# A change to a kernel

A Trainium2 kernel in raw Bass. Each change is traced through the code before it is run; then its result is given, and at the end why.

## The inputs

From the reference program:

~~~python
kernel_name = 'mk_recurrent_d1_jaxref_r4_e008f3'
_drawn_inputs = setup_inputs
def setup_inputs(seed: int=0):
    np.random.seed(seed)
    _w = jnp.asarray
    def _L0_attn_setup():
        import jax, jax.numpy as jnp
        import numpy as np
        D_MODEL = 256
        N_STATE = 256
        def _ssm_scan(A, B_x):
            a = jnp.broadcast_to(A, B_x.shape)
            def combine(c1, c2):
                a1, b1 = c1
                a2, b2 = c2
                return (a1 * a2, a2 * b1 + b2)
            _, h = jax.lax.associative_scan(combine, (a, B_x), axis=1)
            return h
        key = jax.random.key(seed)
        k_x, k_A, k_Bw, k_Bb, k_Cw, k_Cb = jax.random.split(key, 6)
        x = jax.random.normal(k_x, (8, 512, D_MODEL), dtype=jnp.float32)
        log_A = jax.random.normal(k_A, (N_STATE,), dtype=jnp.float32) * 0.1 - 1.0
        bnd_B = 1.0 / np.sqrt(D_MODEL)
        B_w = jax.random.uniform(k_Bw, (N_STATE, D_MODEL), minval=-bnd_B, maxval=bnd_B, dtype=jnp.float32)
        B_b = jax.random.uniform(k_Bb, (N_STATE,), minval=-bnd_B, maxval=bnd_B, dtype=jnp.float32)
        bnd_C = 1.0 / np.sqrt(N_STATE)
        C_w = jax.random.uniform(k_Cw, (D_MODEL, N_STATE), minval=-bnd_C, maxval=bnd_C, dtype=jnp.float32)
        C_b = jax.random.uniform(k_Cb, (D_MODEL,), minval=-bnd_C, maxval=bnd_C, dtype=jnp.float32)
        return {'x': x, 'log_A': log_A, 'B_w': B_w, 'B_b': B_b, 'C_w': C_w, 'C_b': C_b}
    _L0_attn_in = _L0_attn_setup()
    def _L0_ffn_setup():
        import jax, jax.numpy as jnp
        import numpy as np
        B, S, H, I, E, TOP_K = (1, 512, 256, 512, 8, 2)
        key = jax.random.key(seed)
        ks = jax.random.split(key, 6)
        x = jax.random.normal(ks[0], (B, S, H), dtype=jnp.float32)
        Wr = jax.random.normal(ks[1], (H, E), dtype=jnp.float32) * (1.0 / np.sqrt(H))
        br = jnp.zeros((E,), dtype=jnp.float32)
        W1 = jax.random.normal(ks[2], (E, H, I), dtype=jnp.float32) * (1.0 / np.sqrt(H))
        W3 = jax.random.normal(ks[3], (E, H, I), dtype=jnp.float32) * (1.0 / np.sqrt(H))
        W2 = jax.random.normal(ks[4], (E, I, H), dtype=jnp.float32) * (1.0 / np.sqrt(I))
        return {'x': x, 'Wr': Wr, 'br': br, 'W1': W1, 'W3': W3, 'W2': W2}
    _L0_ffn_in = _L0_ffn_setup()
    _d = {'L0_attn_x': _L0_attn_in['x'], 'L0_attn_log_A': _L0_attn_in['log_A'], 'L0_attn_B_w': _L0_attn_in['B_w'], 'L0_attn_B_b': _L0_attn_in['B_b'], 'L0_attn_C_w': _L0_attn_in['C_w'], 'L0_attn_C_b': _L0_attn_in['C_b'], 'L0_ffn_Wr': _L0_ffn_in['Wr'], 'L0_ffn_br': _L0_ffn_in['br'], 'L0_ffn_W1': _L0_ffn_in['W1'], 'L0_ffn_W3': _L0_ffn_in['W3'], 'L0_ffn_W2': _L0_ffn_in['W2']}
    _x0 = _d['L0_attn_x']
    _d['L0_attn_x'] = jax.random.normal(jax.random.fold_in(jax.random.key(seed), 1), (8, 1024, 256), dtype=_x0.dtype)
    del _x0
    return _d
def setup_inputs(seed=0):
    import zlib
    import numpy as np
    out = dict(_drawn_inputs(seed))
    spreads = {'L0_ffn_br': (0.0, 0.293)}
    factors = {'L0_attn_log_A': 64.0, 'L0_attn_B_b': 8.0, 'L0_attn_C_b': 6.491}
    for name, (base, spread) in spreads.items():
        noise = np.random.default_rng([zlib.crc32(name.encode()), seed]).standard_normal(out[name].shape)
        drawn = base * np.exp(spread * noise) if base else spread * noise
        out[name] = jnp.asarray(drawn.astype(out[name].dtype))
    for name, factor in factors.items():
        out[name] = (out[name] * factor).astype(out[name].dtype)
    return out
~~~

## The kernel

This version passes the check below. Parts that the changes do not touch are left out, as marked.

~~~python
from contextlib import ExitStack, contextmanager
import concourse.bass as bass
from concourse import mybir
P = 128
BATCH, SEQ, D = 8, 1024, 256
E, I = 8, 512
N_STATE = 256
EPS = 1e-5
T = BATCH * SEQ
TILES = T // P
CT = 4
CHUNKS = TILES // CT
CW = CT * P
KD = D // P
ROW = D + 2
KI = I // P
KN = N_STATE // P
TW = 2 * P
EXP_TILES = 2 * T // TW + E - 1
SLOT_TILES = EXP_TILES * TW // P
SLOTS = SLOT_TILES * P
PAIRS = 2 * TILES
W_COLS = 2 * KD * I + KI * D
W3_AT, W2_AT = KD * I, 2 * KD * I
W_PARTS = ((0, KD * I), (W3_AT, KD * I), (W2_AT, KI * D))
LO_AT = W2_AT
LN_GROUPS = ((0, 2), (2, 4), (4, 8), (8, 12), (12, 14), (14, 16))
LN_GROUP = [n for n, (a, b) in enumerate(LN_GROUPS) for c in range(a, b)]
XN_HOME = CHUNKS - 2
# ... lines 30 to 42 stand in the diff
        yield n * step + start
def build(nc, x, log_A, B_w, B_b, C_w, C_b, Wr, br, W1, W3, W2, out):
    f32, f32r, bf16, i32 = mybir.dt.float32, mybir.dt.float32r, mybir.dt.bfloat16, mybir.dt.int32
    ALU, ACT, AX = mybir.AluOpType, mybir.ActivationFunctionType, mybir.AxisListType
    x_v = x.rearrange("b (j p) d -> p (b j) d", p=P)
    out_v = out.rearrange("b (j p) d -> p (b j) d", p=P)
    xn_rows = nc.dram_tensor("xn_rows", [T + TW, ROW], f32).ap()
    xn_v = xn_rows[0:T, 0:D].rearrange("(j p) d -> p j d", p=P)
    weights_v = xn_rows[0:T, D:ROW].rearrange("(j p) k -> p j k", p=P)
    y_rows = nc.dram_tensor("y_rows", [T + TW, D], f32).ap()
    y_v = y_rows[0:T, :].rearrange("(j p) d -> p j d", p=P)
    ctx = ExitStack()
    with ctx:
        def sb(name, shape, dt, where=ctx):
            return where.enter_context(nc.sbuf_tensor(name, shape, dt))
        def sem(name):
            return ctx.enter_context(nc.semaphore(name))
        x_sb = sb("x_sb", [P, TILES, D], f32)
        h_sb = sb("h_sb", [P, BATCH * KN * SEQ], f32)
        ident = sb("ident", [P, P], f32)
        token_idx = sb("token_idx", [P, SLOT_TILES], i32)
        choice_of = sb("choice_of", [P, SLOT_TILES], f32)
        new_expert = sb("new_expert", [P, EXP_TILES], i32)
        weights = sb("weights", [P, TILES, 2], f32)
        A_sb = sb("A_sb", [P, KN], f32)
        Bb_sb = sb("Bb_sb", [P, KN], f32)
        with ExitStack() as head:
            xnT = sb("xnT", [P, CHUNKS, KD, CW], f32, head)
            scratch = sb("scratch", [P, 2 * CT * D], f32, head)
            BwT = sb("BwT", [P, KD, N_STATE], f32, head)
            Wr_sb = sb("Wr_sb", [P, KD, E], f32, head)
            Wr_q = sb("Wr_q", [P, KD, Q], f32, head)
            stats = sb("stats", [P, 4, CT, 6], f32, head)
            meanvar = sb("meanvar", [P, CHUNKS, CT, 2], f32, head)
            rstd = sb("rstd", [P, CHUNKS, CT], f32, head)
# ... lines 78 to 86 stand in the diff
            xg = sb("xg", [P, XG_RING, 2, ROW], f32, mid)
            xh = sb("xh", [P, KD * TW], f32r, mid)
            xl = sb("xl", [P, KD * TW], f32r, mid)
            hbuf = sb("hbuf", [P, KI * TW], f32, mid)
            hh = sb("hh", [P, 2, KI * TW], f32r, mid)
            hl = sb("hl", [P, 2, KI * TW], f32r, mid)
            y_sb = sb("y_sb", [P, Y_RING, 2, D], f32, mid)
            y_low = sb("y_low", [P, 2, D], f32, mid)
            w_slot = sb("w_slot", [P, SLOT_TILES], f32, mid)
        with ExitStack() as tail:
            Cw_raw = sb("Cw_raw", [P, KD, N_STATE], f32, tail)
            Cb_raw = sb("Cb_raw", [P, D], f32, tail)
            CwT = sb("CwT", [P, KN * D], f32, tail)
            Cb_rows = sb("Cb_rows", [P, 2 * D], f32r, tail)
            Cb_hi = sb("Cb_hi", [P, D], f32r, tail)
            pick = sb("pick", [P, P], f32r, tail)
            pad_to_weights = sb("pad_to_weights", [P, W_COLS - 2 * KN * D - 4 * D - P], f32, tail)
            yy = sb("yy", [P, CHUNKS, CT * D], f32, tail)
        del pad_to_weights
# ... lines 106 to 112 stand in the diff
            at = cursor[0]
            cursor[0] += cols
            assert cursor[0] <= BATCH * KN * SEQ
            v = h_sb[:, at:at + cols]
            return v if dt == f32 else v.bitcast(dt)
        Bw_raw = xnT[:, CHUNKS - 1, 0, :].rearrange("p (k d) -> p k d", k=KN)
# ... lines 119 to 141 stand in the diff
        bank = [ctx.enter_context(nc.psum_tensor(f"bank{n}", [P, 512], f32)) for n in range(8)]
        ps_logitsT, ps_logits = bank[6], (bank[4], bank[5], bank[7], bank[6])
        ps_rank, ps_count = bank[5], bank[6]
        ps_edges, ps_hist, ps_cum, ps_val = bank[7], bank[5], bank[6], bank[7]
        ps_gate, ps_up, ps_xT, ps_y = (bank[0], bank[1]), (bank[2], bank[3]), bank[4], (bank[5], bank[7])
        x_loaded = [sem(f"x_loaded{c}") for c in range(CHUNKS)]
        small_loaded = sem("small_loaded")
        bw_loaded = sem("bw_loaded")
        xn_stored = [sem(f"xn_stored{b}") for b in range(BATCH)]
        consts_ready = sem("consts_ready")
        pool_step = sem("pool_step")
        A_ready = sem("A_ready")
        BwT_psum, BwT_ready = sem("BwT_psum"), sem("BwT_ready")
        stats_ready, meanvar_ready, root_ready, rstd_ready = sem("stats_ready"), sem("meanvar_ready"), sem("root_ready"), sem("rstd_ready")
        xn_dve_ready, xn_pool_ready, xn_act_ready = sem("xn_dve_ready"), sem("xn_pool_ready"), sem("xn_act_ready")
        xnT_psum, xnT_ready, router_done = sem("xnT_psum"), sem("xnT_ready"), sem("router_done")
        Wr_ready, logitsT_ready, logits_psum = sem("Wr_ready"), sem("logitsT_ready"), sem("logits_psum")
# ... lines 159 to 168 stand in the diff
        raw_loaded = [sem(f"raw_loaded{n}") for n in (1, 3, 2)]
        w_high = [sem(f"w_high{n}") for n in (1, 3, 2)]
        w_low = [sem(f"w_low{n}") for n in (1, 3, 2)]
        xg_loaded = [sem(f"xg_loaded{q}") for q in range(XG_RING)]
        xT_psum, xh_ready, xl_ready = sem("xT_psum"), sem("xh_ready"), sem("xl_ready")
# ... lines 174 to 180 stand in the diff
        CwT_ready, Cb_hi_ready, Cb_ready = sem("CwT_ready"), sem("Cb_hi_ready"), sem("Cb_ready")
        y_loaded = [sem(f"y_loaded{c}") for c in range(CHUNKS)]
        s_psum = sem("s_psum")
        g_ready, u_ready, out_ready = sem("g_ready"), sem("u_ready"), sem("out_ready")
        out_stored = sem("out_stored")
        def h_half(g0, q):
            return h_sb[:, bass.ds(g0 * SEQ, KN * SEQ)].rearrange("p (m s) -> p m s", m=KN)[:, :, q * CW:(q + 1) * CW]
        def wait_apart(eng, semaphore, value):
            eng.wait_ge(semaphore, value)
            eng.sem_inc(waits_passed, 1)
        def w_part(n, low):
            at, cols = W_PARTS[n]
            if n == 2:
                return W_sb[:, 2 * at:2 * (at + cols)].rearrange("p (k s d) -> p k s d", k=KI, s=2)[:, :, low, :]
            return W_sb[:, low * LO_AT + at:low * LO_AT + at + cols]
        def raw_part(n):
            at, cols = W_PARTS[n]
            return raw[:, at:at + cols].rearrange("p (k d) -> p k d", k=KI) if n == 2 else raw[:, at:at + cols]
        block = ctx.enter_context(nc.Block())
        @block.sync
        def _(eng):
# ... lines 202 to 207 left out
            for c in range(CHUNKS):
                wait_xn(c)
                eng.dma_start(xn_v[:, c * CT:(c + 1) * CT, :], xn_of(c)).then_inc(xn_stored[c // 2], 16)
            W_v = (W1.rearrange("e (k p) i -> p e k i", p=P), W3.rearrange("e (k p) i -> p e k i", p=P),
                   W2.rearrange("e (k p) d -> p e k d", p=P))
            def zero_rows():
                eng.wait_ge(zeros_ready, 1)
                for n in range(ZERO_PARTS):
                    j = TILES // ZERO_PARTS
                    eng.dma_start(y_v[:, n * j:(n + 1) * j, :], zeros[:, 0:D].unsqueeze(1).broadcast_to([P, j, D])).then_inc(rows_zeroed, 16)
                for rows in (xn_rows, y_rows):
# ... lines 219 to 233 stand in the diff
            for row in CB_ROWS:
                eng.dma_start(Cb_raw[row:row + 1, :], C_b.rearrange("(a n) -> a n", a=1)).then_inc(c_loaded, 16)
            eng.wait_ge(tile_done, EXP_TILES)
            for q in range(Y_RING):
                eng.wait_ge(y_stored[q], 32 * len(range(q, EXP_TILES, Y_RING)))
# ... lines 239 to 243 left out
            for n in range(2):
                at = (CHUNKS - 1) * CT + n * CT // 2
                eng.wait_ge(out_ready, 2 * CHUNKS - 1 + n)
                eng.dma_start(out_v[:, at:at + CT // 2, :], x_sb[:, at:at + CT // 2, :]).then_inc(out_stored, 16)
            eng.wait_ge(out_stored, 16 * (CHUNKS + 1))
        @block.gpsimd
        def _(eng):
            done = [0]
            def link(ins):
                done[0] += 1
                ins.then_inc(pool_step, 1)
                eng.wait_ge(pool_step, done[0])
            for m in (ident, before):
                eng.memset(m[:, :], 0.0 if m is ident else 1.0).then_inc(pool_step, 1)
            eng.memset(ones, 1.0)
# ... lines 259 to 273 stand in the diff
                wait_apart(eng, rstd_ready, LN_GROUP[c] + 1)
                for t in POOL_TILES:
# ... lines 276 to 282 stand in the diff
            tile_no = iota_f[:, 0:EXP_TILES]
            link(eng.tensor_scalar(pool_t, tile_no, starts[:, 1:2], None, ALU.is_equal))
            for e in range(2, E):
                link(eng.tensor_scalar(pool_u, tile_no, starts[:, e:e + 1], float(e), ALU.is_equal, ALU.mult))
# ... lines 287 to 293 stand in the diff
                                           in_offset=bass.IndirectOffsetOnAxis(ap=token_idx[:, 2 * i + t:2 * i + t + 1], axis=0))\
                       .then_inc(xg_loaded[i % XG_RING], 16)
            def scatter(i):
                wait_apart(eng, y_ready, i + 1)
                if i:
                    eng.wait_ge(y_stored[(i - 1) % Y_RING], 32 * ((i - 1) // Y_RING + 1))
                for t in range(2):
                    eng.indirect_dma_start(out=y_rows,
                                           out_offset=bass.IndirectOffsetOnAxis(ap=token_idx[:, 2 * i + t:2 * i + t + 1], axis=0),
                                           in_=y_sb[:, i % Y_RING, t, :], in_offset=None, bounds_check=T + TW - 1, oob_is_err=True,
                                           compute_op=ALU.add)\
                       .then_inc(y_stored[i % Y_RING], 16)
            eng.wait_ge(tables_ready, 1)
# ... lines 307 to 313 stand in the diff
            for i in range(EXP_TILES):
                if i + XG_RING < EXP_TILES:
                    wait_apart(eng, slot_weighed, i + 1)
                    gather(i + XG_RING)
                scatter(i)
        @block.scalar
        def _(eng):
# ... lines 321 to 324 left out
            eng.dma_start(br_sb[:, :], br.rearrange("(a e) -> a e", a=1).broadcast_to([P, E])).then_inc(small_loaded, 16)
            def keep_xnT(c):
                eng.wait_ge(xnT_psum, c + 1)
                for k in range(KD):
                    last = eng.activation(xnT[:, c, k, :], bank[c % 2 * 2 + k][:, :], ACT.Copy)
                last.then_inc(xnT_ready, 1)
            def keep_logits(g):
# ... lines 332 to 334 left out
                eng.activation(logitsT[:, g % 2 * CW:(g % 2 + 1) * CW], ps_logitsT[:, :], ACT.Copy).then_inc(logitsT_ready, 1)
            def take_root(n):
                a, b = LN_GROUPS[n]
                eng.wait_ge(meanvar_ready, n + 1)
                eng.activation(root[:, a * CT:b * CT].rearrange("p (c t) -> p c t", t=CT), meanvar[:, a:b, :, 1], ACT.Sqrt,
                               bias=eps_sb[:, :]).then_inc(root_ready, 1)
            def scale_xn(c):
                eng.wait_ge(rstd_ready, LN_GROUP[c] + 1)
                for t in ACT_TILES:
                    last = eng.activation(xn_of(c)[:, t, :], x_sb[:, c * CT + t, :], ACT.Identity,
                                          scale=rstd[:, c, t:t + 1], bias=shift[:, c, t:t + 1])
# ... lines 346 to 349 left out
            eng.activation(BwT[:, :, :], bank[5][:, :].rearrange("p (k n) -> p k n", k=KD), ACT.Copy).then_inc(BwT_ready, 1)
            eng.wait_ge(small_loaded, 64)
            eng.activation(Wr_q[:, :, 0:E], Wr_sb[:, :, :], ACT.Copy).then_inc(Wr_ready, 1)
# ... lines 353 to 357 left out
                    take_root(LN_GROUP[c + 1])
                if c >= 7 and c % 4 == 3:
                    keep_logits(c // 4 - 1)
            keep_xnT(CHUNKS - 1)
# ... lines 362 to 368 stand in the diff
            for c in range(BX_BEFORE):
                if c == 2:
                    eng.wait_ge(top2_ready, 1)
                    eng.activation(weights[:, :, 1], m2, ACT.Exp).then_inc(ratio_ready, 1)
                if c == 3:
                    eng.activation(A_sb[:, :], A_sb[:, :], ACT.Sigmoid).then_inc(A_ready, 1)
                    eng.wait_ge(weights_ready, 1)
# ... lines 376 to 403 stand in the diff
                return eng.value_load(new_expert[0:1, bass.ds(i, 1)], min_val=0, max_val=E - 1)
            def high_if(e, n):
# ... lines 406 to 423 stand in the diff
            def silu(i, n):
                if not isinstance(i, int) or i:
                    eng.wait_ge(hl_ready, 2 * i + (n - 1))
                eng.wait_ge(gate_psum, 2 * i + (n + 1))
# ... lines 428 to 431 left out
            def keep_y_low(i):
                eng.wait_ge(slot_weighed, i + 1)
                for t in range(2):
                    eng.activation(y_low[:, t, :], ps_y[t][:, D:2 * D], ACT.Identity, scale=w_slot[:, bass.ds(2 * i + t, 1)]).then_inc(y_low_ready, 1)
# ... lines 436 to 475 left out
            eng.wait_ge(tile_done, EXP_TILES)
# ... lines 477 to 481 left out
        def _(eng):
            done = [0]
            def link(ins, between=lambda: None):
                done[0] += 1
                ins.then_inc(dve_step, 1)
                between()
                eng.wait_ge(dve_step, done[0])
# ... lines 489 to 498 left out
            def invert_root(n, a, b, between):
                mean, var = meanvar[:, a:b, :, 0], meanvar[:, a:b, :, 1]
                r0, t0, t1 = (v[:, at + a * CT:at + b * CT].rearrange("p (c t) -> p c t", t=CT)
# ... lines 502 to 508 left out
                eng.scalar_tensor_tensor(out=shift[:, a:b, :], in0=mean, scalar=-1.0, in1=r, op0=ALU.mult, op1=ALU.mult).then_inc(rstd_ready, 1)
# ... lines 510 to 528 left out
            def tiles(v):
# ... lines 530 to 535 left out
            eng.wait_ge(xn_stored[BATCH - 1], 32)
# ... lines 537 to 553 left out
            eng.tensor_tensor(m2, m2, m1, ALU.subtract).then_inc(top2_ready, 1)
# ... lines 555 to 559 left out
            eng.tensor_tensor(w2, w2, w1, ALU.subtract).then_inc(weights_ready, 1)
# ... lines 561 to 568 left out
            link(eng.tensor_single_scalar(total_i, total_i, TW.bit_length() - 1, ALU.logical_shift_right))
            link(eng.tensor_copy(tiles_of, total_i))
            link(eng.tensor_tensor_scan(ends, ones[:, 0:E], tiles_of, 0.0, ALU.mult, ALU.add))
            link(eng.tensor_tensor(starts, ends, tiles_of, ALU.subtract))
            link(eng.tensor_scalar(base, starts, float(TW), None, ALU.mult))
            eng.tensor_tensor(T3, T3, per_expert(base), ALU.add)
            link(eng.tensor_tensor(T0, T0, per_expert(base), ALU.add))
            eng.tensor_tensor(T1, T1, T3, ALU.mult).then_inc(slots_ready, 1)
            link(eng.tensor_tensor(T2, T2, T3, ALU.mult))
            by_choice = slot.rearrange("p (j k) -> p j k", k=2)
            eng.tensor_reduce(by_choice[:, :, 0], T1, AX.X, ALU.add)
            link(eng.tensor_reduce(by_choice[:, :, 1], T2, AX.X, ALU.add))
            def halves(value, value_i, part, lo, hi):
                link(eng.tensor_copy(value_i, value))
                link(eng.tensor_single_scalar(part, value_i, P - 1, ALU.bitwise_and))
                link(eng.tensor_copy(lo, part))
                link(eng.tensor_single_scalar(part, value_i, 7, ALU.logical_shift_right))
                link(eng.tensor_copy(hi, part))
            halves(slot, slot_i, part_i, slot_lo, slot_hi)
# ... lines 588 to 629 stand in the diff
                return eng.value_load(new_expert[0:1, bass.ds(i, 1)], min_val=0, max_val=E - 1)
            def low_if(e, n):
                with eng.If(e > 0):
                    eng.wait_ge(w_high[n], e + 1)
                    low(n)
            def x_low(i, q):
                eng.wait_ge(xh_ready, i + 1)
                eng.tensor_tensor(xl[:, :], ps_xT[:, :], xh[:, :].bitcast(f32), ALU.subtract).then_inc(xl_ready, 1)
                for t in range(2):
                    at = bass.ds(2 * i + t, 1)
                    last = eng.scalar_tensor_tensor(out=w_slot[:, at], in0=xg[:, q, t, D + 1:D + 2], scalar=choice_of[:, at],
                                                    in1=xg[:, q, t, D:D + 1], op0=ALU.mult, op1=ALU.add)
                last.then_inc(slot_weighed, 1)
            def mul_up(i, n):
# ... lines 644 to 646 left out
                eng.tensor_tensor(half, half, ps_up[n][:, :], ALU.mult).then_inc(h_ready, 1)
            def h_low(i, r, n):
                cols = slice(n * 512, (n + 1) * 512)
                eng.wait_ge(hh_ready, 2 * i + (n + 1))
                eng.tensor_tensor(hl[:, r, cols], hbuf[:, cols], hh[:, r, cols].bitcast(f32), ALU.subtract).then_inc(hl_ready, 1)
# ... lines 652 to 659 left out
            def expert_step(i, n, stored=None, w2=True, gate=True, xT=True):
# ... lines 661 to 672 left out
                if xT:
                    x_low(i + 2, (n + 2) % XG_RING)
                h_low(i + 1, 1 - r, 0)
                if xT:
                    low_if(e_next, 1)
                h_low(i + 1, 1 - r, 1)
# ... lines 679 to 684 stand in the diff
            expert_step(-1, 3, w2=False)
            eng.wait_ge(A_ready, 1)
            eng.wait_ge(bx_ready, 2 * CHUNKS)
            def step_and_scan(i0, n, **how):
                expert_step(i0 + n, n, **how)
                h_b = h_sb[:, bass.ds(i0 * (KN * SEQ // 4), KN * SEQ)]
                at = n * CW
                if n % 2:
                    eng.wait_ge(scan_done, i0 + n)
                eng.tensor_tensor_scan(h_b[:, at:at + CW], A_sb[:, n // 2:n // 2 + 1].broadcast_to([P, CW]),
                                       h_b[:, at:at + CW], h_b[:, at - 1:at] if n % 2 else 0.0,
                                       ALU.mult, ALU.add).then_inc(scan_done, 1)
            for n in range(4):
                step_and_scan(0, n, w2=n > 0, stored=32 if n == 3 else None)
            with loop(eng, 4, 4 * BATCH, 4) as i0:
                for n in range(4):
                    step_and_scan(i0, n, stored=i0 * 16 + (n - 1) // 2 * 32)
            with loop(eng, 4 * BATCH, EXP_TILES - 3, 4) as i0:
# ... lines 703 to 710 left out
            eng.wait_ge(dve_step, done[0])
# ... lines 712 to 718 left out
            for n in range(2):
                eng.tensor_tensor(Cb_rows[low, n * D:(n + 1) * D], Cb_raw[low, :], Cb_hi[low, :].bitcast(f32), ALU.subtract).then_inc(Cb_ready, 1)
            def apply(c):
                eng.wait_ge(g_ready, c + 1)
                for n, b in enumerate(S_BANKS[c % len(S_BANKS)]):
                    two = yy[:, c, n * 512:(n + 1) * 512]
                    eng.wait_ge(s_psum, 2 * c + n + 1)
                    eng.tensor_tensor(two, two, bank[b][:, :], ALU.mult).then_inc(u_ready, 1)
            def add_x(c, n):
                eng.wait_ge(u_ready, 2 * c + n + 1)
                x_g = x_sb[:, c * CT + n * CT // 2:c * CT + (n + 1) * CT // 2, :].rearrange("p t d -> p (t d)")
                eng.tensor_tensor(x_g, yy[:, c, n * 512:(n + 1) * 512], x_g, ALU.add).then_inc(out_ready, 1)
# ... lines 731 to 738 left out
        def _(eng):
# ... lines 740 to 764 left out
            def transpose_logits(g):
                eng.wait_ge(logitsT_ready, g + 1)
                for t in range(CT):
                    at = g % 2 * CW + t * P
# ... lines 769 to 782 left out
            def make_bx(c, q, reused, between=lambda n: None):
                for m in range(KN):
                    if reused:
                        eng.wait_ge(bx_ready, 2 * c + m - 3)
                    for k in range(KD):
                        last = eng.matmul(bank[2 * q + m][:, :], BwT[:, k, m * P:(m + 1) * P],
                                          xnT[:, bass.ds(c, 1), k, :].rearrange("p a c -> p (a c)"), start=k == 0, stop=k == KD - 1)
                        if k < KD - 1:
                            between(m * KD + k)
                    last.then_inc(bx_psum, 1)
                    between(m * KD + KD - 1)
            for c in range(3):
                make_bx(c, c % 2, c >= 2)
            eng.wait_ge(top2_ready, 1)
            eng.matmul(ps_rank[:, :], before, tab[3], start=True, stop=True)
            eng.matmul(ps_count[:, :], ones, tab[3], start=True, stop=True).then_inc(rank_psum, 1)
            for c in range(3, 5):
                make_bx(c, c % 2, True)
            eng.wait_ge(slots_ready, 1)
# ... lines 802 to 834 stand in the diff
                    for t in range(2):
                        last = eng.transpose(ps_xT[:, k * TW + t * P:k * TW + (t + 1) * P], xg[:, r, t, k * P:(k + 1) * P], ident[:, :])
                last.then_inc(xT_psum, 1)
            def product(o, w_at, done):
                for m in range(KI):
                    part = o[m // 2][:, m % 2 * TW:(m % 2 + 1) * TW]
                    for k in range(KD):
                        at = w_at + k * I + m * P
                        high, low = W_sb[:, at:at + P], W_sb[:, LO_AT + at:LO_AT + at + P]
# ... lines 844 to 846 left out
                        last = eng.matmul(part, high, x_l, start=False, stop=k == KD - 1)
                    if m % 2:
                        last.then_inc(done, 1)
            def gate(i, first=False):
                if not first:
# ... lines 852 to 859 left out
            def down(i, r, first=False, last=False):
                if last:
                    eng.wait_ge(hl_ready, 2 * i + 2)
                    eng.wait_ge(w_low[2], E)
# ... lines 864 to 867 left out
                for t in range(2):
                    for k in range(KI):
                        at = 2 * (W2_AT + k * D)
# ... lines 871 to 901 left out
            eng.wait_ge(scan_done, 4 * BATCH)
# ... lines 903 to 916 left out
            for c in range(CHUNKS):
                if c == 2:
                    eng.wait_ge(y_ready, EXP_TILES)
# ... lines 920 to 935 left out
~~~

## The check

Each version is built for the chip and then run in the instruction-level simulator with its race detector on. The run must end, and the outputs must be finite and agree with the reference within bounds. A version can fail by a data race, a semaphore race, a deadlock, NaN or inf, wrong values, a read of memory that it has not written, or a refusal by the build. The simulator fills memory that was never written with NaN and refuses most reads of bytes that still belong to an earlier tile. The race detector takes semaphore waits and drains, with what follows from them, as order. Queue order serves between TensorE's matmuls and transposes, except in the row-tile case below; on another engine it does not order a compute instruction's write after an earlier compute instruction's read, whatever the distance. It also counts as data races, when nothing orders them, two engines on one PSUM bank and 32-partition quadrant, reads included; two matmuls from different row tiles of one tiling mode into one bank and quadrant; and two Pool instructions in which different Q7 cores both read or both write the same 16 partitions, the cores being counted from each operand's start partition. A wait on an engine's compute instruction covers its earlier compute instructions. Most reads of SBUF or PSUM bytes last written under another tensor's name are refused, padding included.

## Change 1, to the kernel above

~~~diff
--- before.py
+++ after.py
@@ -30,13 +30,13 @@
 DVE_TILES, POOL_TILES, ACT_TILES = (0,), (1,), (2, 3)
 Q = 32
 LOWEST = -3.0e38
-XG_RING, Y_RING, OH_RING = 4, 2, 8
+XG_RING, Y_RING, OH_RING = 4, 2, 3
 CB_ROWS = (0, 32)
 S_BANKS = ((0, 1), (2, 3), (4, 6), (5, 7))
-BX_BEFORE = 8
 ZERO_PARTS = 4
-BX_PAIRS = PAIRS // (CHUNKS - BX_BEFORE)
-ACT_PAIRS = (5, 13)
+BX_BEFORE, BX_AFTER = 7, 12
+BATCH_TILES = 4
+BATCHES = TILES // BATCH_TILES
 @contextmanager
 def loop(eng, start, end, step):
     with eng.Fori(0, (end - start) // step) as n:
@@ -78,9 +78,7 @@
             shift = sb("shift", [P, CHUNKS, CT], f32, head)
             br_sb = sb("br_sb", [P, E], f32, head)
             eps_sb = sb("eps_sb", [P, 1], f32, head)
-            distance = sb("distance", [P, 2, SLOT_TILES], bf16, head)
-            minus_val = sb("minus_val", [P, 1], f32, head)
-            zero_bf = sb("zero_bf", [P, SLOT_TILES], bf16, head)
+            zero_bf = sb("zero_bf", [P, 2 * SLOT_TILES], bf16, head)
         with ExitStack() as mid:
             raw = sb("raw", [P, W_COLS], f32, mid)
             W_sb = sb("W_sb", [P, 2 * W_COLS], f32r, mid)
@@ -106,7 +104,7 @@
         def xn_of(c):
             part = h_sb[:, c * CT * D:(c + 1) * CT * D] if c < XN_HOME else scratch[:, (c - XN_HOME) * CT * D:(c - XN_HOME + 1) * CT * D]
             return part.rearrange("p (t d) -> p t d", t=CT)
-        zeros = xnT[:, 3, 0, 0:ROW]
+        zeros = xnT[:, 2, 0, 0:ROW]
         tab = [scratch[:, n * 512:(n + 1) * 512] for n in range(4)]
         cursor = [(BATCH - 1) * KN * SEQ]
         def late(cols, dt=f32):
@@ -119,23 +117,31 @@
         root, newton = xnT[:, CHUNKS - 1, 1, 0:TILES], xnT[:, CHUNKS - 1, 1, TILES:3 * TILES]
         before = late(P)
         ones = late(P)
-        iota_bf = late(SLOT_TILES // 2, bf16)
+        iota_two = late(SLOT_TILES, bf16)
         iota_f = late(SLOT_TILES)
-        token_val = late(2)
+        token_val, edge_step = late(1), late(1)
         rank_desc = late(E)
         slot = tab[3][:, 2 * SLOT_TILES:2 * SLOT_TILES + PAIRS]
-        slot_lo, slot_hi = late(PAIRS), late(PAIRS)
+        slot_lo, slot_hi = late(PAIRS // 2, bf16), late(PAIRS // 2, bf16)
         m1, m2 = late(TILES), late(TILES)
         key = tab[3][:, 512 - TILES:512]
         total, tiles_of, ends, starts, base = late(E), late(E), late(E), late(E), late(E)
         total_i = late(E, i32)
-        edge, edge_lo, edge_hi = late(4), late(4), late(4)
+        edge, edge_lo, edge_hi = late(4), late(2, bf16), late(2, bf16)
         edge_i, edge_part = late(4, i32), late(4, i32)
-        logitsT = h_sb[:, cursor[0]:cursor[0] + 2 * CW]
-        L_ring = late(OH_RING * P // 2, bf16).rearrange("p (r c) -> p r c", r=OH_RING)
-        R_ring = late(OH_RING * SLOT_TILES // 2, bf16).rearrange("p (r c) -> p r c", r=OH_RING)
+        logitsT = late(2 * CW)
+        def one_hot_places(flat, tiles, cols):
+            return flat[:, 0:tiles * 2 * cols].rearrange("p (n c k) -> p n c k", n=tiles, k=2)
+        edge_L = one_hot_places(logitsT[:, 0:CW].bitcast(bf16), 2, P)
+        edge_R = one_hot_places(logitsT[:, CW:2 * CW].bitcast(bf16), 2, SLOT_TILES) if 2 * SLOT_TILES <= CW else None
+        rings = xnT[:, 3:BX_BEFORE, :, :].rearrange("p c k n -> p (c k n)").bitcast(bf16)
+        L_cols, R_cols = 2 * BATCH_TILES * P, 2 * BATCH_TILES * SLOT_TILES
+        L_ring = [one_hot_places(rings[:, r * L_cols:(r + 1) * L_cols], BATCH_TILES, P) for r in range(OH_RING)]
+        R_ring = [one_hot_places(rings[:, OH_RING * L_cols + r * R_cols:OH_RING * L_cols + (r + 1) * R_cols], BATCH_TILES, SLOT_TILES)
+                  for r in range(OH_RING)]
         wide = [tab[1 + n // 3][:, (n % 3) * SLOT_TILES:(n % 3 + 1) * SLOT_TILES] for n in range(8)]
-        hist, cum, val, t0, t1, t2 = wide[0], wide[1], wide[2], wide[3], wide[4], wide[5]
+        hist, cum, val, t0, token_step = wide[0], wide[1], wide[2], wide[3], wide[4]
+        trash = hist
         t0_i, t1_i = wide[6].bitcast(i32), wide[7].bitcast(i32)
         slot_i, part_i = t0_i[:, 0:PAIRS], t1_i[:, 0:PAIRS]
         pool_u, pool_t, pool_v = (tab[0][:, n * SLOT_TILES:n * SLOT_TILES + EXP_TILES] for n in range(3))
@@ -159,10 +165,9 @@
         dve_step, waits_passed = sem("dve_step"), sem("waits_passed")
         top2_ready, rank_psum, slots_ready = sem("top2_ready"), sem("rank_psum"), sem("slots_ready")
         ratio_ready, weights_ready, w_stored = sem("ratio_ready"), sem("weights_ready"), sem("w_stored")
-        zeros_ready, rows_zeroed, trash_ready = sem("zeros_ready"), sem("rows_zeroed"), sem("trash_ready")
+        zeros_ready, rows_zeroed, token_step_ready = sem("zeros_ready"), sem("rows_zeroed"), sem("token_step_ready")
         edges_psum, edges_ready = sem("edges_psum"), sem("edges_ready")
-        hist_psum, hist_ready, cum_psum, cum_used = sem("hist_psum"), sem("hist_ready"), sem("cum_psum"), sem("cum_used")
-        onehot_act_ready, near_ready = sem("onehot_act_ready"), sem("near_ready")
+        hist_psum, hist_ready, cum_psum, cum_ready = sem("hist_psum"), sem("hist_ready"), sem("cum_psum"), sem("cum_ready")
         onehot_ready, onehot_used, table_psum, tables_ready = sem("onehot_ready"), sem("onehot_used"), sem("table_psum"), sem("tables_ready")
         tiles_ready = sem("tiles_ready")
         bx_psum, bx_ready = sem("bx_psum"), sem("bx_ready")
@@ -174,7 +179,7 @@
         gate_psum, up_psum, silu_ready, h_ready = sem("gate_psum"), sem("up_psum"), sem("silu_ready"), sem("h_ready")
         hh_ready, hl_ready = sem("hh_ready"), sem("hl_ready")
         tile_done, y_low_ready, y_ready = sem("tile_done"), sem("y_low_ready"), sem("y_ready")
-        slot_weighed = sem("slot_weighed")
+        slot_weighed, choice_ready = sem("slot_weighed"), sem("choice_ready")
         y_stored = [sem(f"y_stored{q}") for q in range(Y_RING)]
         scan_done = sem("scan_done")
         c_loaded, rows_cleared, CwT_psum = sem("c_loaded"), sem("rows_cleared"), sem("CwT_psum")
@@ -219,15 +224,16 @@
                     cols = rows.shape[1]
                     eng.dma_start(rows[T:T + TW, :].rearrange("(t p) d -> p t d", p=P),
                                   zeros[:, 0:cols].unsqueeze(1).broadcast_to([P, 2, cols])).then_inc(rows_zeroed, 16)
-            eng.wait_ge(bx_psum, 2 * 3)
+            eng.wait_ge(bx_psum, 2 * 2)
             for e in range(E):
                 for n, (at, cols) in enumerate(W_PARTS):
                     if e:
                         eng.wait_ge(w_low[n], e)
+                    elif n == 2:
+                        zero_rows()
+                        eng.wait_ge(rows_zeroed, 16 * (ZERO_PARTS + 2))
                     k = W_v[n].shape[2]
                     eng.dma_start(raw[:, at:at + cols].rearrange("p (k i) -> p k i", k=k), W_v[n][:, e, :, :]).then_inc(raw_loaded[n], 16)
-                if e == 0:
-                    zero_rows()
             for n in range(3):
                 eng.wait_ge(w_low[n], E)
             eng.dma_start(Cw_raw[:, :, :], C_w.rearrange("(k p) n -> p k n", p=P)).then_inc(c_loaded, 16)
@@ -259,15 +265,16 @@
             eng.memset(eps_sb[:, :], EPS)
             eng.memset(zero_bf[:, :], 0.0)
             eng.memset(Wr_q[:, :, :], 0.0)
-            eng.iota(iota_bf, [[1, SLOT_TILES]], base=0, channel_multiplier=0, allow_small_or_imprecise_dtypes=True)
+            eng.iota(iota_two, [[1, SLOT_TILES], [0, 2]], base=0, channel_multiplier=0, allow_small_or_imprecise_dtypes=True)
             eng.iota(iota_f, [[1, SLOT_TILES]], base=0, channel_multiplier=0, allow_small_or_imprecise_dtypes=True)
-            eng.iota(token_val, [[P, 2]], base=1, channel_multiplier=1, allow_small_or_imprecise_dtypes=True)
-            eng.iota(minus_val[:, :], [[0, 1]], base=-1 - P, channel_multiplier=-1, allow_small_or_imprecise_dtypes=True)
+            eng.iota(token_val, [[0, 1]], base=1, channel_multiplier=1, allow_small_or_imprecise_dtypes=True)
             eng.iota(rank_desc, [[-1, E]], base=E, channel_multiplier=0, allow_small_or_imprecise_dtypes=True)
             done[0] += 2
             eng.wait_ge(pool_step, done[0])
             eng.affine_select(out=ident[:, :], in_=ident[:, :], compare_op=ALU.not_equal, fill=1.0, base=0,
                               pattern=[[-1, P]], channel_multiplier=1)
+            eng.affine_select(out=edge_step, in_=ones[:, 0:1], compare_op=ALU.is_gt, fill=1.0 - TILES, base=P - E,
+                              pattern=[[0, 1]], channel_multiplier=-1)
             eng.affine_select(out=before, in_=before, compare_op=ALU.is_gt, fill=0.0, base=0,
                               pattern=[[1, P]], channel_multiplier=-1).then_inc(consts_ready, 1)
             for c in range(CHUNKS):
@@ -276,7 +283,7 @@
                     last = eng.tensor_scalar(xn_of(c)[:, t, :], x_sb[:, c * CT + t, :], meanvar[:, c, t, 0:1], rstd[:, c, t:t + 1],
                                              ALU.subtract, ALU.mult)
                 last.then_inc(xn_pool_ready, 1)
-            eng.wait_ge(bx_psum, 2 * 4)
+            eng.wait_ge(bx_psum, 2 * 3)
             eng.memset(zeros, 0.0).then_inc(zeros_ready, 1)
             eng.wait_ge(slots_ready, 1)
             eng.wait_ge(edges_psum, 1)
@@ -287,7 +294,10 @@
                 link(eng.tensor_tensor(pool_t, pool_t, pool_u, ALU.add))
             eng.tensor_copy(new_expert[:, :], pool_t).then_inc(tiles_ready, 1)
             eng.wait_ge(cum_psum, 1)
-            eng.iota(hist, [[0, EXP_TILES], [P, 2]], base=T, channel_multiplier=1, allow_small_or_imprecise_dtypes=True).then_inc(trash_ready, 1)
+            link(eng.iota(trash, [[0, EXP_TILES], [P, 2]], base=T, channel_multiplier=1, allow_small_or_imprecise_dtypes=True))
+            wait_apart(eng, cum_ready, 1)
+            link(eng.tensor_scalar(token_step, cum, float(P), -1.0, ALU.mult, ALU.add))
+            eng.tensor_tensor(token_step, token_step, trash, ALU.subtract).then_inc(token_step_ready, 1)
             def gather(i):
                 for t in range(2):
                     eng.indirect_dma_start(out=xg[:, i % XG_RING, t, :], out_offset=None, in_=xn_rows,
@@ -307,7 +317,7 @@
             for b in range(BATCH):
                 eng.wait_ge(xn_stored[b], 32)
             eng.wait_ge(rows_zeroed, 16 * (ZERO_PARTS + 2))
-            eng.wait_ge(bx_psum, 2 * CHUNKS)
+            eng.wait_ge(bx_psum, 2 * BX_AFTER)
             eng.wait_ge(w_stored, 16)
             for i in range(XG_RING):
                 gather(i)
@@ -362,7 +372,7 @@
             keep_logits(CHUNKS // 4 - 1)
             def keep_bx(c0, q, m):
                 eng.wait_ge(bx_psum, 2 * (c0 + q) + m + 1)
-                if isinstance(c0, int) and q == m == 0 and c0 < XN_HOME:
+                if q == m == 0 and c0 < XN_HOME:
                     eng.wait_ge(xn_stored[c0 // 2], 32)
                 eng.activation(h_half(c0, q)[:, m, :], bank[2 * q + m][:, :], ACT.Identity,
                                bias=Bb_sb[:, m:m + 1]).then_inc(bx_ready, 1)
@@ -376,28 +386,9 @@
                     eng.dma_start(weights_v, weights[:, :, :], allow_slow_non_contiguous=True).then_inc(w_stored, 16)
                 for m in range(KN):
                     keep_bx(c // 2 * 2, c % 2, m)
-            def one_hots(s, k):
-                r, n = ACT_PAIRS[k] % OH_RING, s * BX_PAIRS + ACT_PAIRS[k]
-                eng.wait_ge(onehot_used, n + 1)
-                for v, value in ((0, slot_lo), (1, slot_hi)):
-                    last = eng.activation(distance[:, v, :], iota_bf, ACT.Abs, bias=value[:, bass.ds(n, 1)], scale=-1.0)
-                last.then_inc(near_ready, 1)
-                eng.wait_ge(near_ready, s * len(ACT_PAIRS) + k + 1)
-                eng.activation(L_ring[:, r, :], distance[:, 0, 0:P], ACT.Relu, bias=token_val[:, 1:2], scale=minus_val[:, :])
-                eng.activation(R_ring[:, r, :], distance[:, 1, :], ACT.Relu, bias=ones[:, 0:1], scale=-1.0).then_inc(onehot_act_ready, 1)
-            def one_hots_and_bx(c0, q, keep=True):
+            for c in range(BX_BEFORE, BX_AFTER):
                 for m in range(KN):
-                    for k, at in enumerate(ACT_PAIRS):
-                        if at * KN // BX_PAIRS == m:
-                            one_hots(c0 + (q - BX_BEFORE), k)
-                    if keep:
-                        keep_bx(c0, q, m)
-            for b in range(BX_BEFORE // 2, BATCH):
-                eng.wait_ge(xn_stored[b], 32)
-            eng.wait_ge(hist_ready, 1)
-            with loop(eng, BX_BEFORE, CHUNKS - 2, 2) as c0:
-                for q in range(2):
-                    one_hots_and_bx(c0, q)
+                    keep_bx(c // 2 * 2, c % 2, m)
             def high(n):
                 eng.activation(w_part(n, 0), raw_part(n), ACT.Copy).then_inc(w_high[n], 1)
             def next_expert(i):
@@ -406,18 +397,16 @@
                 with eng.If(e > 0):
                     eng.wait_ge(raw_loaded[n], e * 16 + 16)
                     high(n)
-            for q in range(2):
-                one_hots_and_bx(CHUNKS - 2, q, keep=False)
-            eng.wait_ge(bx_psum, 2 * 9)
-            eng.wait_ge(rows_zeroed, 16 * (ZERO_PARTS + 2))
+            eng.wait_ge(table_psum, 1)
             for n in range(3):
                 eng.wait_ge(raw_loaded[n], 16)
                 high(n)
-            eng.wait_ge(tables_ready, 1)
-            eng.wait_ge(tiles_ready, 1)
-            for q in range(2):
+            for c in range(BX_AFTER, CHUNKS):
+                if c == CHUNKS - 2:
+                    eng.wait_ge(tables_ready, 1)
+                    eng.wait_ge(tiles_ready, 1)
                 for m in range(KN):
-                    keep_bx(CHUNKS - 2, q, m)
+                    keep_bx(c // 2 * 2, c % 2, m)
             def x_high(i):
                 eng.wait_ge(xT_psum, i + 1)
                 eng.activation(xh[:, :], ps_xT[:, :], ACT.Copy).then_inc(xh_ready, 1)
@@ -588,42 +577,42 @@
             eng.wait_ge(edges_psum, 1)
             link(eng.tensor_copy(edge, ps_edges[:, :].rearrange("p (g c) -> p g c", g=4)[:, :, 0]))
             halves(edge, edge_i, edge_part, edge_lo, edge_hi)
-            def one_hots(r, lo, hi, v, sem_ready):
-                if v is None:
-                    eng.tensor_scalar(L_ring[:, r, :], iota_bf[:, 0:P], lo, None, ALU.is_equal)
-                else:
-                    eng.tensor_scalar(L_ring[:, r, :], iota_bf[:, 0:P], lo, v, ALU.is_equal, ALU.mult)
-                eng.tensor_scalar(R_ring[:, r, :], iota_bf, hi, None, ALU.is_equal).then_inc(sem_ready, 1)
-            for g in range(4):
-                one_hots(g, edge_lo[:, g:g + 1], edge_hi[:, g:g + 1], None, edges_ready)
+            def one_hots(out, index, tiles, cols):
+                iota = iota_two[:, 0:2 * cols].rearrange("p (c k) -> p c k", k=2).unsqueeze(1).broadcast_to([P, tiles, cols, 2])
+                two = index.rearrange("p (n k) -> p n k", k=2).unsqueeze(2).broadcast_to([P, tiles, cols, 2])
+                return eng.tensor_tensor(out, iota, two, ALU.is_equal)
+            def batch(b):
+                r, at = b % OH_RING, slice(b * 2 * BATCH_TILES, (b + 1) * 2 * BATCH_TILES)
+                if b >= OH_RING:
+                    eng.wait_ge(onehot_used, b - OH_RING + 1)
+                def compare_hi():
+                    one_hots(R_ring[r], slot_hi[:, at], BATCH_TILES, SLOT_TILES)
+                link(one_hots(L_ring[r], slot_lo[:, at], BATCH_TILES, P), compare_hi)
+                flat = L_ring[r].rearrange("p n c k -> p (n c k)")
+                eng.tensor_scalar(flat, flat, token_val, None, ALU.mult).then_inc(onehot_ready, 1)
+            def edge_tiles():
+                one_hots(edge_R, edge_hi, 2, SLOT_TILES)
+            link(one_hots(edge_L, edge_lo, 2, P), edge_tiles)
+            last_edges = edge_L[:, 1, :, 1]
+            eng.tensor_scalar(last_edges, last_edges, edge_step, None, ALU.mult).then_inc(edges_ready, 1)
             eng.wait_ge(hist_psum, 1)
             eng.tensor_copy(hist, ps_hist[:, 0:SLOT_TILES]).then_inc(hist_ready, 1)
+            batch(0)
             eng.wait_ge(cum_psum, 1)
             link(eng.tensor_tensor_scan(t0, ones[:, 0:1].broadcast_to([P, SLOT_TILES]), ps_cum[:, SLOT_TILES:2 * SLOT_TILES], 0.0, ALU.mult, ALU.add))
             link(eng.tensor_tensor(t0, t0, ps_cum[:, SLOT_TILES:2 * SLOT_TILES], ALU.subtract))
-            link(eng.tensor_tensor(cum, t0, ps_cum[:, 0:SLOT_TILES], ALU.add))
-            with eng.Fori(0, PAIRS // BX_PAIRS) as s:
-                for at in range(BX_PAIRS):
-                    if at not in ACT_PAIRS:
-                        n, r = s * BX_PAIRS + at, at % OH_RING
-                        eng.wait_ge(onehot_used, n + 1)
-                        one_hots(r, slot_lo[:, bass.ds(n, 1)], slot_hi[:, bass.ds(n, 1)], token_val[:, r % 2:r % 2 + 1], onehot_ready)
+            eng.tensor_tensor(cum, t0, ps_cum[:, 0:SLOT_TILES], ALU.add).then_inc(cum_ready, 1)
+            for b in range(1, BATCHES):
+                batch(b)
+            eng.wait_ge(token_step_ready, 1)
             eng.wait_ge(table_psum, 1)
-            link(eng.tensor_copy(val, ps_val[:, 0:SLOT_TILES]))
-            link(eng.tensor_scalar(t0_i, val, -1.0, 0.0, ALU.add, ALU.max))
-            eng.wait_ge(trash_ready, 1)
-            eng.scalar_tensor_tensor(out=hist, in0=val, scalar=1.0, in1=hist, op0=ALU.is_lt, op1=ALU.mult)
-            eng.tensor_scalar(val, val, 1.0, None, ALU.is_ge)
-            link(eng.tensor_single_scalar(t1_i, t0_i, P - 1, ALU.bitwise_and))
-            link(eng.tensor_copy(t0, t1_i))
-            link(eng.tensor_single_scalar(t1_i, t0_i, 7, ALU.logical_shift_right))
-            eng.tensor_copy(choice_of[:, :], t1_i)
-            link(eng.tensor_copy(t0_i, cum))
-            link(eng.tensor_single_scalar(t1_i, t0_i, TILES - 1, ALU.bitwise_and))
-            link(eng.tensor_copy(t2, t1_i))
-            link(eng.scalar_tensor_tensor(out=t0, in0=t2, scalar=float(P), in1=t0, op0=ALU.mult, op1=ALU.add))
-            link(eng.tensor_tensor(val, t0, val, ALU.mult))
-            eng.tensor_tensor(token_idx[:, :], val, hist, ALU.add).then_inc(tables_ready, 1)
+            first, second = ps_val[:, 0:SLOT_TILES], ps_val[:, SLOT_TILES:2 * SLOT_TILES]
+            link(eng.tensor_copy(val, first))
+            link(eng.tensor_tensor(val, val, second, ALU.add))
+            link(eng.scalar_tensor_tensor(out=t0, in0=val, scalar=1.0, in1=token_step, op0=ALU.is_ge, op1=ALU.mult))
+            link(eng.tensor_tensor(val, val, trash, ALU.add))
+            eng.tensor_tensor(token_idx[:, :], t0, val, ALU.add).then_inc(tables_ready, 1)
+            eng.tensor_scalar(choice_of[:, :], second, 1.0, None, ALU.is_ge).then_inc(choice_ready, 1)
             def low(n):
                 eng.tensor_tensor(w_part(n, 1), raw_part(n), w_part(n, 0).bitcast(f32), ALU.subtract).then_inc(w_low[n], 1)
             def next_expert(i):
@@ -679,6 +668,7 @@
             for n in range(2):
                 eng.wait_ge(w_high[n], 1)
                 low(n)
+            eng.wait_ge(choice_ready, 1)
             x_low(0, 0)
             eng.wait_ge(w_high[2], 1)
             low(2)
@@ -802,33 +792,33 @@
             for g in range(4):
                 last = eng.transpose(ps_edges[:, g * P:(g + 1) * P], tab[0][:, g * P:(g + 1) * P], ident[:, :])
             last.then_inc(edges_psum, 1)
-            for c in range(5, 7):
+            for c in range(5, BX_BEFORE):
                 make_bx(c, c % 2, True)
-            eng.wait_ge(edges_ready, 4)
+            eng.wait_ge(edges_ready, 1)
             for g in range(4):
-                last = eng.matmul(ps_hist[:, 0:SLOT_TILES], L_ring[:, g, :], R_ring[:, g, :], start=g == 0, stop=g == 3)
+                last = eng.matmul(ps_hist[:, 0:SLOT_TILES], edge_L[:, g // 2, :, g % 2], edge_R[:, g // 2, :, g % 2], start=g == 0, stop=g == 3)
             last.then_inc(hist_psum, 1)
+            eng.matmul(ps_val[:, 0:2 * SLOT_TILES], zero_bf[:, 0:P], zero_bf[:, :], start=True, stop=False)
             eng.wait_ge(hist_ready, 1)
             eng.matmul(ps_cum[:, 0:SLOT_TILES], before, hist, start=True, stop=False)
             eng.matmul(ps_cum[:, 0:SLOT_TILES], ident[:, :], hist, start=False, stop=True)
             eng.matmul(ps_cum[:, SLOT_TILES:2 * SLOT_TILES], ones, hist, start=True, stop=True).then_inc(cum_psum, 1)
-            eng.matmul(ps_val[:, 0:SLOT_TILES], zero_bf[:, 0:P], zero_bf[:, :], start=True, stop=False).then_inc(onehot_used, OH_RING)
-            make_bx(7, 1, True)
-            def invert(s, at):
-                by_act = sum(a < at for a in ACT_PAIRS)
-                if at in ACT_PAIRS:
-                    eng.wait_ge(onehot_act_ready, s * len(ACT_PAIRS) + by_act + 1)
-                else:
-                    eng.wait_ge(onehot_ready, s * (BX_PAIRS - len(ACT_PAIRS)) + at - by_act + 1)
-                eng.matmul(ps_val[:, 0:SLOT_TILES], L_ring[:, at % OH_RING, :], R_ring[:, at % OH_RING, :],
-                           start=False, stop=False).then_inc(onehot_used, 1)
-            with eng.Fori(0, (CHUNKS - BX_BEFORE) // 2) as s:
-                for q in range(2):
-                    def some_pairs(n):
-                        for k in range(BX_PAIRS // 4):
-                            invert(s * 2 + q, n * (BX_PAIRS // 4) + k)
-                    make_bx(s * 2 + (BX_BEFORE + q), q, True, between=some_pairs)
-            eng.matmul(ps_val[:, 0:SLOT_TILES], zero_bf[:, 0:P], zero_bf[:, :], start=False, stop=True).then_inc(table_psum, 1)
+            def invert(b):
+                eng.wait_ge(onehot_ready, b + 1)
+                for n in range(BATCH_TILES):
+                    for k in range(2):
+                        last = eng.matmul(ps_val[:, k * SLOT_TILES:(k + 1) * SLOT_TILES], L_ring[b % OH_RING][:, n, :, k],
+                                          R_ring[b % OH_RING][:, n, :, k], start=False, stop=False)
+                last.then_inc(onehot_used, 1)
+            for c in range(BX_BEFORE, BX_AFTER):
+                def some_batches(n):
+                    at, of = (c - BX_BEFORE) * KN * KD + n, (BX_AFTER - BX_BEFORE) * KN * KD
+                    for b in range(at * BATCHES // of, (at + 1) * BATCHES // of):
+                        invert(b)
+                make_bx(c, c % 2, True, between=some_batches)
+            eng.matmul(ps_val[:, 0:2 * SLOT_TILES], zero_bf[:, 0:P], zero_bf[:, :], start=False, stop=True).then_inc(table_psum, 1)
+            for c in range(BX_AFTER, CHUNKS):
+                make_bx(c, c % 2, True)
             def transpose_x(r, loaded):
                 eng.wait_ge(xg_loaded[r], loaded)
                 for k in range(KD):
~~~

### Trace

1. The hunks, in order.
 - Constants: OH_RING 8→3, BX_BEFORE 7, BX_AFTER 12, BATCH_TILES 4, BATCHES 16.
 - `distance` and `minus_val` go, and `zero_bf` doubles. `zeros` moves to xnT chunk 2.
 - `late` names: `iota_two`, `edge_step`, bf16 `slot_lo`/`slot_hi`/`edge_lo`/`edge_hi`, and `logitsT` through `late`. The rings move to xnT chunks 3..6. `trash` aliases `hist`, and `token_step` is wide[4].
 - Semaphores: token_step_ready, cum_ready and choice_ready come in; trash_ready, near_ready, onehot_act_ready and cum_used go.
 - Sync: first weights after bx_psum 4, with `zero_rows` before part 2.
 - Pool: new iotas, an `affine_select` into `edge_step`, the `token_step` arithmetic, and gathers after bx_psum 24.
 - ACT: the one-hots go; `keep_bx` is unrolled, with table_psum before `high`.
 - DVE: batched one-hots and new token arithmetic.
 - PE: `ps_val` widens to 284 columns, with sixteen batches spread over chunks 7..11.

2. Sizes. T=8192, TILES=64, SLOT_TILES=142, EXP_TILES=71, PAIRS=128. The `late` columns are 128+128+142+142+2+8+64+64+64+64+40+8+4+2+2+4+4+1024 = 1894, and 2048 remain past 14336. The rings take 3*(1024+1136)=6480 bf16 of 8192. `edge_R` needs 568 of 1024. All fit, and `ps_val` at 284 columns stays in one bank.

3. Can the raw load or the zeros hit live xnT? A chunk is 4096 B. `raw` is 12288 B, so parts 1 and 3 cover chunks 0 and 1, and part 2 covers chunk 2. Sync waits bx_psum 4 for the first two. Part 2 waits all of rows_zeroed, which follows the Pool memset after bx_psum 6. The zeros are read before they are overwritten, so this closes.

4. Rings against chunks 3..6: `batch(0)` follows `wait_ge(hist_psum, 1)`, which PE raises after `make_bx` 5 and 6. `W_sb` covers bytes 12288..36864, chunks 3..8. ACT's `high` waits table_psum, raised after the last `invert` and after `make_bx(11)`. `xg` spans 36864..45120, inside chunks 9..11, and Pool waits bx_psum 24. `xl` ends at 49216, inside chunk 12, but its write follows a PE transpose issued after `make_bx(15)`. No overlap is left open.

5. The batch ring. Batch 0 writes slot 0 unguarded. Batch 3 waits onehot_used 1 and batch 15 waits 13. Within a batch, `link` waits for L before the in-place multiply, and the multiply's onehot_ready also covers the earlier R. PE's slots `at` run 0..19, and `at*16//20` covers batches 0..15 once each.

6. Deadlock? ACT keeps chunks 7..11 before waiting table_psum. PE's chunk 11 needs bx_ready 19 and 20, both from earlier chunks. PE's chunk 14 needs chunk 12 kept, which follows `high`, whose loads depend on early events. Pool's cum_ready comes from DVE after batch 0, and DVE waits token_step_ready only after its batches. No cycle.

7. Does the ACT write of h for chunks 14 and 15 erase live `late` data? It waits tables_ready and tiles_ready. The only DVE work after tables_ready is `choice_of`, which reads bank 7. Chunks 8, 10 and 12 wait their own xn_stored at q==0, so the removed loop of waits is replaced.

8. Values. `edge_step` is 1 for p<120 and 1-64=-63 for p>=120. At g=3 that marks edges 504..511, tile 63 of all experts if the table is tile-major; the lines fixing that layout are left out. Then 63 ones and one -63 sum to zero per expert, so `cum` equals the old value masked with 63. An occupied slot gives (128*cum-1-trash)+(val+trash), the token; an empty one gives trash. Every bf16 number involved is an integer of magnitude at most 142, hence exact. The second choice is read from columns 142..283.

9. PSUM. The zero matmul starts bank 7 over all 284 columns after edges_ready, and DVE read `ps_edges` before raising that. Later products use start=False. Each new DVE instruction takes one PSUM operand. `choice_of` reads bank 7 after tables_ready; the next PE user of that bank is `down`, which rests on later DVE results. `x_low` is preceded by `wait_ge(choice_ready, 1)`.

10. Operands: `one_hots` patterns have three free dimensions at most, and the stride-2 bf16 matmul operands name partitions in dim 0 only. The Pool operands are all in SBUF.

11. The new Pool instruction near the top: `eng.affine_select(out=edge_step, in_=ones[:, 0:1], ...)`. Who wrote `ones`, and what orders it? `eng.memset(ones, 1.0)` runs on Pool with no increment. Before it come `memset(ident)` and `memset(before)`, each with `then_inc(pool_step, 1)`. After it come the other memsets and the iotas, none with an increment. Then `done[0] += 2` and `eng.wait_ge(pool_step, done[0])`, with done equal to 2.

12. Value 2 is reached by the two memsets issued before the one of `ones`. A wait covers an instruction's predecessors, and `ones` is a successor. Does anything else stand between? The `affine_select` on `ident` carries no wait, and consts_ready is raised later and not waited on by Pool here. So the read of `ones` has only queue order behind its write.

13. Does queue order serve? The Trainium skill, on the GPSIMD engine, says that consecutive Pool instructions are not a barrier and that completion gates only what waits on the semaphore. Its measured hazard is for partitions of a different core. Here both operands start at partition 0, so each core reads what it wrote itself and the value is probably right. The detector, however, counts waits and drains as order, and the code spends waits even on distant same-engine reads: scan_done, choice_ready, and this very pool_step wait for `ident`. Other readers of `ones` come after consts_ready and are covered.

14. Forecast. Memory reuse, ring counts, the token algebra and the wait graph close. The one access left with no semaphore is the Pool read of `ones` into `edge_step`: it sits at the start and is the same on every schedule. The likeliest first failure is a reported data race. Some doubt remains, since the same cores touch the same partitions in order, seven instructions apart or more.

Verdict before the run: it fails with a data race (chance of passing: 42 in 100).

### Result

The version failed with a data race.

~~~text
RaceCondition: Single-core race (core 0)
READ(h_sb) without proper synchronization with prior op WRITE(h_sb) which is Pool instruction #7, but this READ is only synchronized with Pool instructions through #6.
Prior Instruction I-250 :  PL Memset out=[dt.float32@h_sb_set+14464:[[16384, 128], [1, 128]]] mode=Const constant=1065353216 
Current Instruction I-262 :  PL TensorScalarAffineSelect out=[dt.float32@h_sb_set+14877:[[16384, 128], [1, 1]]] in=[R[Pool_val_-1032060928_263], dt.float32@h_sb_set+14464:[[16384, 128], [1, 1]]] base=120 pattern=[[0, 1]] channel_multiplier=-1 compare_op=AluOpType.is_gt fill_value=nan 
~~~

## Trying a fix

Steps 11 to 13 found this fault. Instruction #7, I-250, is the constant memset of `ones` at h_sb+14464; I-262 is the `affine_select` into `edge_step` at +14877, covered only through #6. Issuing that memset first puts it under the existing wait for 2.

~~~diff
--- before.py
+++ after.py
@@ -260,7 +260,7 @@
                 ins.then_inc(pool_step, 1)
                 eng.wait_ge(pool_step, done[0])
+            eng.memset(ones, 1.0)
             for m in (ident, before):
                 eng.memset(m[:, :], 0.0 if m is ident else 1.0).then_inc(pool_step, 1)
-            eng.memset(ones, 1.0)
             eng.memset(eps_sb[:, :], EPS)
             eng.memset(zero_bf[:, :], 0.0)
~~~

The wait for `pool_step` at 2 follows both counted memsets, and the memset of `ones` now precedes them, so the wait covers it. No count and no address changes, and later links still start from 2. The remaining risk is a fault that this early stop hid: the order of the edge table behind the -63, the `fill_value=nan` that the message prints for `edge_step`, or an ordering gap in the batched one-hots. Chance of passing: 77 in 100.

The patched version passed the check.

The pass confirms that the memset of `ones` now lies under the wait on `pool_step`; the patched version was not run on a chip. The patch cures the fault. No wait or increment is added, every part of the change stays, and no overlap is given up. The risks that the forecast listed did not show in this run.

## Why change 1 failed

The check takes semaphore waits and drains as order, and a wait on an engine's compute instruction covers that instruction and its earlier compute instructions. It does not cover a write issued after the last counted one, even on the same engine.

In the original kernel Pool's selects read only `ident` and `before`, the two tiles whose memsets carry the counted increments.

On a chip harm is unlikely (not run): both operands start at partition 0, so each Q7 core reads bytes it wrote itself. The Trainium skill's GPSIMD page puts the stale-read hazard on partitions another core wrote, and says a core starts the next instruction after finishing its share.

The trace in hindsight. The trace's forecast of a data race was right, and by the true cause. Steps 11 to 13 decided it. The message settles the doubt left in steps 13 and 14: queue order alone was not accepted, even with eight Pool instructions between write and read.

Two statements are too wide. Step 7, "The only DVE work after tables_ready is `choice_of`": `low(n)` and `x_low(0, 0)` follow as well, though their printed operands lie outside the `late` columns. Step 9, "Each new DVE instruction takes one PSUM operand", should say at most one: the one-hot compares and the multiplies by `token_val` and `edge_step` take none.

Step 8 rested on left-out lines for the table layout, and step 9 in part on the body of `down`. The patched version's pass supports the token algebra, ring and wait-graph steps, since the patch leaves them unchanged.

To carry over. When a change adds an instruction that reads a buffer written earlier on the same engine, TensorE aside, find that buffer's writer and check that a drain, or a wait for a value that is reached only with or after an increment on that write or on a later compute instruction of that engine, orders the read. Increments issued before the write do not cover it.
